# A change to a kernel

A Trainium2 kernel in raw Bass. Each change is traced through the code before it is run; then its result is given, and at the end why.

## The inputs

From the reference program:

~~~python
kernel_name = 'mk_hybrid_d1_jaxref_r4_762c19'
~~~

The reference program's inputs, by name, type and shape:

~~~text
L0_attn_a_x: float32 [8, 512, 256]
L0_attn_a_W_in: float32 [256, 1160]
L0_attn_a_W_out: float32 [512, 256]
L0_attn_a_dt_bias: float32 [8]
L0_attn_a_A_log: float32 [8]
L0_attn_a_D_skip: float32 [8]
L0_attn_a_norm_weight: float32 [512]
L0_attn_b_Wq: float32 [256, 256]
L0_attn_b_Wk: float32 [256, 256]
L0_attn_b_Wv: float32 [256, 256]
L0_attn_b_Wb: float32 [256, 8]
L0_attn_b_ln_w: float32 [256]
L0_attn_b_ln_b: float32 [256]
L0_ffn_w1_w: float32 [1024, 256]
L0_ffn_w1_s: float32 [1024]
L0_ffn_w2_w: float32 [1024, 256]
L0_ffn_w2_s: float32 [1024]
L0_ffn_h1_w: float32 [1024, 1024]
L0_ffn_h1_s: float32 [1024]
L0_ffn_h2_w: float32 [1024, 1024]
L0_ffn_h2_s: float32 [1024]
L0_ffn_w3_w: float32 [256, 1024]
L0_ffn_w3_s: float32 [256]
~~~

## The kernel

This version passes the check below. Parts that the changes do not touch are left out, as marked.

~~~python
from contextlib import ExitStack
import concourse.bass as bass
from concourse import mybir
F32 = mybir.dt.float32
F32R = mybir.dt.float32r
BF16 = mybir.dt.bfloat16
ALU = mybir.AluOpType
ACT = mybir.ActivationFunctionType
AX = mybir.AxisListType
P = 128
B, L, D = 8, 512, 256
NT = L // P
SLOTS = 3
EPS = 1e-5
H, HP, N = 8, 64, 64
DI = H * HP
PAIRS = 16
W_IN = 2 * DI + 2 * N + H
DH, HD = 8, 32
BLK = 32
NB = P // BLK
G = 2
W_QKVB = 3 * D + DH
HID = 1024
KT = HID // P
TOK = 256
UNITS = L // TOK
SLICES = KT + KT // 2 + KT // 2 + 1 + 1
HSLICES = KT + KT // 2 + KT // 2
SSM_STEPS = 8
D1_STEPS, SUB_STEPS, D2_STEPS = 5, 16, 3 + 2 * NB
SUB0 = D1_STEPS * NT
D20 = SUB0 + SUB_STEPS
def spread(shares):
    unit = [(1, 4)] * KT + [(0.5, 8)] * (2 * KT) + [(1, 1)] + [(0.5, 8)] * 2
    parts = unit * UNITS
    total, whole = sum(c for _, c in parts), sum(shares)
    plan, spent, due, i = [], 0, 0, 0
    for share in shares:
        due += share * total / whole
        done = 0
        while i < len(parts) and spent + parts[i][1] / 2 <= due + 1e-6:
            done += parts[i][0]
            spent += parts[i][1]
            i += 1
        plan.append(done)
    plan[-1] += sum(p for p, _ in parts[i:])
    return plan
SSM_PLAN = spread([1, 4, 5, 3, 2, 3, 1, 0] * NT)
DELTA_PLAN = spread([2, 4, 2, 2, 1] * NT + [1] * (SUB_STEPS - 1) + [6] + ([1, 1] + [1.2] * (2 * NB) + [1]) * NT)
assert sum(SSM_PLAN) == sum(DELTA_PLAN) == UNITS * SLICES
PI = 3.141592653589793
TWO_PI_HI = 6.28125
TWO_PI_LO = 2 * PI - TWO_PI_HI
MAGIC = 1.5 * 2.0 ** 23
PI_SAFE = 3.1415925
FAR = 30000.0
class Signal:
    def __init__(self, handle, per_batch, credit=0):
        self.handle, self.per_batch, self.credit = handle, per_batch, credit
    def at(self, b, n):
        return b * self.per_batch + (n + self.credit)
class Own:
    def __init__(self, eng, sem):
        self.eng, self.sem, self.n = eng, sem, 0
    def restart(self):
        self.eng.sem_clear(self.sem)
        self.n = 0
    def __call__(self, ins):
        self.n += 1
        ins.then_inc(self.sem, 1)
        self.eng.wait_ge(self.sem, self.n)
class Steps:
    def __init__(self, steps):
        self.steps = steps
        self.next = next(steps, None)
    def before(self, position):
        while self.next is not None and self.next < position:
            self.next = next(self.steps, None)
def window(attention, ffn, plan):
    att, mlp, done = Steps(attention), Steps(ffn), 0
    for step, slices in enumerate(plan):
        att.before(step + 1)
        done += slices
        mlp.before(done)
def alone(stage):
    for _ in stage:
        pass
def bcast(ap, axis, n):
    shape = list(ap.unsqueeze(axis).shape)
    shape[axis] = n
    return ap.unsqueeze(axis).broadcast_to(shape)
def hybrid_kernel(nc, x_in, w_in, w_out, dt_bias, a_log, d_skip, norm_w, wqkvb, ln_w, ln_b,
                  w1, w1s, w2, w2s, h1, h1s, h2, h2s, w3, w3s, a_scr, t_scr, out):
    with ExitStack() as ctx:
        def sb(name, shape, dt=F32):
            return ctx.enter_context(nc.sbuf_tensor(name, shape, dt))
        def sem(name):
            return ctx.enter_context(nc.semaphore(name))
# ... lines 100 to 113 left out
        lnw_row = sb("lnw_row", [P, D])
        lnb_row = sb("lnb_row", [P, D])
# ... lines 116 to 137 left out
        fmv = sb("fmv", [P, NT, 2])
# ... lines 139 to 152 left out
        with ExitStack() as ssm:
            def sa(name, shape, dt=F32):
                return ssm.enter_context(nc.sbuf_tensor(name, shape, dt))
# ... lines 156 to 192 left out
        with ExitStack() as dl:
            def sd(name, shape, dt=F32):
                return dl.enter_context(nc.sbuf_tensor(name, shape, dt))
# ... lines 196 to 206 left out
            dve_ = sd("dve_", [P, 1])
            drs = sd("drs", [P, 1])
            with ExitStack() as d1:
                def s1_(name, shape):
                    return d1.enter_context(nc.sbuf_tensor(name, shape, F32))
                q_sb = s1_("q_sb", [P, D])
                k_sb = s1_("k_sb", [P, DH, HD])
                sig = s1_("sig", [P, D + DH])
                beta = sig[:, D:]
                ksq = s1_("ksq", [P, DH, HD])
                kT = s1_("kT", [P, G, P])
                kqpad = s1_("kqpad", [P, 2, 4, P])
                bmask = ksq
                amv = q_sb[:].rearrange("p (h i) -> p h i", h=DH)
            with ExitStack() as d2:
                def s2_(name, shape):
                    return d2.enter_context(nc.sbuf_tensor(name, shape, F32))
                au = s2_("au", [P, BLK, BLK])
                prod = s2_("prod", [P, BLK * BLK])
            with ExitStack() as d3:
                def s3_(name, shape):
                    return d3.enter_context(nc.sbuf_tensor(name, shape, F32))
                tbd = s3_("tbd", [P, DH, P])
                pbd = s3_("pbd", [P, DH, P])
                u_sb = s3_("u_sb", [P, DH, HD])
                w_sb = s3_("w_sb", [P, DH, HD])
                wT = s3_("wT", [P, G, P])
                sbd = xTd
                on = xnd
        F = [ctx.enter_context(nc.psum_tensor(f"F{i}", [P, 512], F32)) for i in range(4)]
        Q = [ctx.enter_context(nc.psum_tensor(f"Q{i}", [P, 512], F32)) for i in range(4)]
        w_dma = sem("w_dma")
        wd_dma = sem("wd_dma")
        wr_dma = sem("wr_dma")
        dve_own, act_own, pool_own = sem("dve_own"), sem("act_own"), sem("pool_own")
        pool_gate = sem("pool_gate")
# ... lines 243 to 249 left out
        d_stats, d_rstd = Signal(sem("d_stats"), UNITS), Signal(sem("d_rstd"), UNITS)
        f_stats, f_rstd = Signal(sem("f_stats"), UNITS), Signal(sem("f_rstd"), UNITS)
        a_xn = Signal(sem("a_xn"), NT)
        a_xTp = Signal(sem("a_xTp"), NT)
# ... lines 254 to 291 left out
        d_clear = Signal(sem("d_clear"), 2)
# ... lines 293 to 315 left out
        d_tst = Signal(sem("d_tst"), 16)
        d_tbd = Signal(sem("d_tbd"), NT * NB * 16)
        d_pbd = Signal(sem("d_pbd"), NT)
        d_uwp = Signal(sem("d_uwp"), NT)
        d_uwc = Signal(sem("d_uwc"), NT)
        d_wTp = Signal(sem("d_wTp"), NT)
        d_wT = Signal(sem("d_wT"), NT)
        d_ws = Signal(sem("d_ws"), NT * NB)
        d_u = Signal(sem("d_u"), NT * NB)
        d_sp = Signal(sem("d_sp"), NT * NB)
        d_s = Signal(sem("d_s"), NT * NB)
        d_o = Signal(sem("d_o"), NT)
        d_ost = Signal(sem("d_ost"), NT)
        d_ors = Signal(sem("d_ors"), NT)
        d_done = Signal(sem("d_done"), NT)
        x_v = x_in.rearrange("(b t p) d -> p b t d", p=P, t=NT)
        o_v = out.rearrange("(b t p) d -> p b t d", p=P, t=NT)
        a_store = a_scr.rearrange("t c h i j -> t c i h j")
        a_load = a_scr.rearrange("t c h i j -> (t c h) (i j)")
        t_store = t_scr.rearrange("t c h j i -> (t c h) (j i)")
        t_load = t_scr.rearrange("t c h j i -> t c j h i")
        block = ctx.enter_context(nc.Block())
        def ffn_dst(j):
            if j < KT:
                return hA_hi[:, j:j + 1, :], hA_lo[:, j:j + 1, :], 1
            if j < KT + KT // 2:
                k = 2 * (j - KT)
                return hB_hi[:, k:k + 2, :], hB_lo[:, k:k + 2, :], 2
            k = 2 * (j - KT - KT // 2)
            return hA_hi[:, k:k + 2, :], hA_lo[:, k:k + 2, :], 2
        XT_SLICE, W3_SLICE = HSLICES, HSLICES + 1
        def bank_of(s):
            return F[(s + 1) % 4]
        @block.sync
        def _(sp):
# ... lines 351 to 353 left out
            for dst, src in ((s1_sb, w1s), (s2_sb, w2s), (sh1_sb, h1s), (sh2_sb, h2s), (nw_sb, norm_w)):
                sp.dma_start(dst[:], src).then_inc(w_dma, 16)
            for dst, src in ((w3s_row, w3s), (lnw_row, ln_w), (lnb_row, ln_b), (bias_row, dt_bias),
                             (a_row, a_log), (d_row, d_skip)):
                sp.dma_start(dst[:], src.partition_broadcast(P)).then_inc(w_dma, 16)
            sp.dma_start(wqkvb_sb[:], wqkvb.rearrange("(k p) n -> p k n", p=P)).then_inc(wd_dma, 16)
            def x_dram(ap, b):
                return ap[:, b] if isinstance(b, int) else ap[:, bass.ds(b, 1)].squeeze(1)
            def x_slot(b):
                return x_sb[:, b % SLOTS] if isinstance(b, int) else x_sb[:, bass.ds(sp.snap(b % SLOTS), 1)].squeeze(1)
            def load(b):
                sp.dma_start(x_slot(b), x_dram(x_v, b)).then_inc(x_loaded.handle, 16)
            def store(b):
                sp.wait_ge(x_final.handle, x_final.at(b, 1))
                sp.dma_start(x_dram(o_v, b), x_slot(b)).then_inc(x_stored.handle, 16)
            def delta(b):
                for t in range(NT):
                    sp.wait_ge(d_am.handle, d_am.at(b, t + 1))
                    for c in range(NB):
                        sp.dma_start(a_store[t, c], amv[BLK * c:BLK * (c + 1)]).then_inc(d_ast.handle, 16)
                sp.wait_ge(d_ast.handle, d_ast.at(b, NT * NB * 16))
                sp.dma_start(au[:].rearrange("p i j -> p (i j)"), a_load).then_inc(d_aun.handle, 16)
                sp.wait_ge(d_inv.handle, d_inv.at(b, 1))
                sp.dma_start(t_store, ti[:].rearrange("p j i -> p (j i)")).then_inc(d_tst.handle, 16)
                sp.wait_ge(d_tst.handle, d_tst.at(b, 16))
                sp.wait_ge(d_clear.handle, d_clear.at(b, 2))
                for t in range(NT):
                    if t:
# ... lines 382 to 399 left out
        def _(pool):
# ... lines 401 to 404 left out
            def select(out_, in_, pattern, op, fill, mult, base=0):
                own(pool.affine_select(out=out_, in_=in_, pattern=pattern, compare_op=op, fill=fill,
                                       base=base, channel_multiplier=mult))
# ... lines 408 to 429 left out
            def rsqrt(ready, value, dst, var, src, done):
                pool.wait_ge(ready.handle, value)
                pool.sem_inc(pool_gate, 1)
                own(pool.tensor_scalar(var, src, EPS, None, ALU.add))
                pool.tensor_tensor(dst, var, neg_half[:, 0:dst.shape[1]], ALU.pow).then_inc(done.handle, 1)
            def rsqrt_delta(p_seq, u):
                s = slice(2 * u, 2 * u + 2)
                rsqrt(d_stats, d_stats.at(p_seq, u + 1), drstd[:, s], dve2[:, s], dmv2[:, s, 1], d_rstd)
            def rsqrt_ssm(b):
                rsqrt(a_stats, a_stats.at(b, 1), rstd[:], ve[:], mv[:, :, 1], a_rstd)
            def rsqrt_ffn(p, u):
                s = slice(2 * u, 2 * u + 2)
                rsqrt(f_stats, f_stats.at(p, u + 1), frstd[:, s], fve[:, s], fmv[:, s, 1], f_rstd)
            def ffn(p, b, final):
                for u in range(UNITS):
                    for j in range(HSLICES):
                        yield u * SLICES + j + 0.5
                        n = u * HSLICES + j
                        pool.wait_ge(f_hi.handle, f_hi.at(p, n + 1))
                        hi, lo, w = ffn_dst(j)
                        pool.tensor_tensor(lo, hid[:, n % 2, 0:w, :], hi.bitcast(F32),
                                           ALU.subtract).then_inc(f_lo.handle, 1)
                    yield u * SLICES + W3_SLICE + 0.5
                    if not final:
                        rsqrt_delta(b, u)
            def ssm_stage(b, p):
                yield 0
                own(pool.memset(cT[:], 0.0))
                own(pool.memset(hst[:], 0.0))
                own(pool.memset(phase[:], 0.0))
                pool.sem_inc(a_clear.handle, 1)
                for t in range(NT):
                    yield SSM_STEPS * t + 2
                    pool.wait_ge(a_zx.handle, a_zx.at(b, t + 1))
                    pool.wait_ge(a_sumc.handle, a_sumc.at(b, t + 1))
                    pool.tensor_tensor(xdt[:], xs[:], bcast(dta[:, 0, :], 2, HP), ALU.mult)
                    pool.tensor_tensor(xD[:], xs[:], bcast(d_row[:], 2, HP), ALU.mult)
                    pool.wait_ge(a_dec.handle, a_dec.at(b, t + 1))
                    own(pool.tensor_tensor(wrow[:], decays[:, 2, :], dta[:, 0, :], ALU.mult))
                    pool.tensor_tensor(wx[:], xs[:], bcast(wrow[:], 2, HP), ALU.mult).then_inc(a_wx.handle, 1)
                    yield SSM_STEPS * t + 5
                    pool.wait_ge(a_ysq.handle, a_ysq.at(b, t + 1))
                    pool.sem_inc(pool_gate, 1)
                    own(pool.tensor_scalar(yve[:], yss[:], 1.0 / DI, EPS, ALU.mult, ALU.add))
                    pool.tensor_tensor(yrstd[:], yve[:], neg_half[:, 0:1], ALU.pow).then_inc(a_yr.handle, 1)
                    yield SSM_STEPS * t + 7
                    if t % 2:
                        rsqrt_ffn(p, t // 2)
            def delta_stage(b, p, next_ssm=True):
                yield 0
                own(pool.memset(kqpad[:], 0.0))
                own(pool.memset(ti[:], 0.0))
                own(pool.affine_select(out=ti[:], in_=ti[:], pattern=[[1, BLK], [-1, BLK]],
                                       compare_op=ALU.not_equal, fill=1.0, base=0, channel_multiplier=0))
                pool.sem_inc(d_clear.handle, 1)
                for t in range(NT):
                    yield D1_STEPS * t + 1
                    pool.wait_ge(d_ss.handle, d_ss.at(b, t + 1))
                    pool.tensor_tensor(rn[:], srow[:], neg_half[:], ALU.pow).then_inc(d_rn.handle, 1)
                    pool.wait_ge(d_beta.handle, d_beta.at(b, t + 1))
                    pool.tensor_tensor(bmask[:], bcast(smask[:], 1, DH), bcast(beta, 2, BLK),
                                       ALU.mult).then_inc(d_bm.handle, 1)
                yield D20 - 1
                pool.wait_ge(d_inv.handle, d_inv.at(b, 1))
                pool.sem_inc(pool_gate, 1)
                own(pool.memset(tbd[:], 0.0))
                own(pool.memset(sbd[:], 0.0))
                own(pool.memset(pbd[:], 0.0))
                pool.sem_inc(d_clear.handle, 1)
                for t in range(NT):
                    yield D20 + D2_STEPS * t + 1
                    if t:
                        pool.wait_ge(d_o.handle, d_o.at(b, t))
                        pool.sem_inc(pool_gate, 1)
                    own(pool.memset(pool_pad[:], 0.0))
                    for c in range(NB):
                        s = slice(BLK * c, BLK * (c + 1))
                        own(pool.tensor_copy(pbd[s, :, s], pc[s, t]))
                    pool.sem_inc(d_pbd.handle, 1)
                    yield D20 + D2_STEPS * t + D2_STEPS - 1
                    if t == NT - 1 and next_ssm:
                        rsqrt_ssm(b + 2)
                    rsqrt(d_ost, d_ost.at(b, t + 1), drs[:], dve_[:], dmv[:, 1:2], d_ors)
                    if t % 2:
                        rsqrt_ffn(p, t // 2)
            own.restart()
            rsqrt_ssm(0)
            alone(ssm_stage(0, 0))
            rsqrt_ssm(1)
            window(ssm_stage(1, 1), ffn(0, 0, False), SSM_PLAN)
            with pool.Fori(1, B - 1) as b:
                own.restart()
                window(delta_stage(b - 1, 2 * b), ffn(2 * b - 1, b, False), DELTA_PLAN)
                window(ssm_stage(b + 1, 2 * b + 1), ffn(2 * b, b - 1, True), SSM_PLAN)
            own.restart()
            window(delta_stage(B - 2, 2 * B - 2, False), ffn(2 * B - 3, B - 1, False), DELTA_PLAN)
            window(delta_stage(B - 1, 2 * B - 1, False), ffn(2 * B - 2, B - 2, True), DELTA_PLAN)
            alone(ffn(2 * B - 1, B - 1, True))
        @block.scalar
        def _(act):
# ... lines 530 to 534 left out
            def xt_high(p, s):
                act.wait_ge(f_ps.handle, f_ps.at(p, s + 1))
                act.copy(xf_hi[:].rearrange("p t k n -> p (t k n)"), bank_of(s)[:]).then_inc(f_xhi.handle, 1)
            def ffn(p, b, more=True):
                for u in range(UNITS):
                    s0 = u * SLICES
# ... lines 541 to 558 left out
            def ssm_stage(b, p):
                for t in range(NT):
                    yield SSM_STEPS * t
                    act.wait_ge(a_xTp.handle, a_xTp.at(b, t + 1))
                    act.copy(xT[:].rearrange("p k n -> p (k n)"), Q[0][:, 0:D]).then_inc(a_xT.handle, 1)
                    yield SSM_STEPS * t + 1
                    nc.scalar.preload_act_table_set("natural_log_exp_and_others")
                    act.wait_ge(a_dtv.handle, a_dtv.at(b, t + 1))
                    own(act.activation(dtab[:], dtv[:], ACT.Abs))
                    own(act.activation(dte[:], dtab[:], ACT.Exp, scale=-1.0))
                    act.activation(dtl[:], dte[:], ACT.Ln, bias=1.0).then_inc(a_soft.handle, 1)
                    act.copy(bc[:].rearrange("p k n -> p (k n)"), Q[3][:, 0:2 * N])
                    act.copy(xs[:].rearrange("p k n -> p (k n)"), Q[2][:])
                    own(act.activation(sz[:], Q[1][:], ACT.Silu))
                    act.sem_inc(a_zx.handle, 1)
                    act.copy(hat[:, :, :, 2 * PAIRS:N], bcast(bc[:, :, 2 * PAIRS:N], 2, H)).then_inc(a_flat.handle, 1)
                    yield SSM_STEPS * t + 2
                    act.wait_ge(a_ang.handle, a_ang.at(b, t + 1))
                    own(act.activation(anga[:], angr[:], ACT.Abs))
                    act.activation(sinT[:], angr[:], ACT.Sin)
                    act.activation(cosT[:], anga[:], ACT.Sin, scale=-1.0, bias=half_pi[:]).then_inc(a_trig.handle, 1)
                    nc.scalar.preload_act_table_set("natural_log_exp_and_others")
                    act.activation(decays[:].rearrange("p k h -> p (k h)"), sums[:, 16:40], ACT.Exp,
                                   scale=-1.0).then_inc(a_dec.handle, 1)
                    act.wait_ge(a_segp.handle, a_segp.at(b, t + 1))
                    act.activation(seg[:, 0:4, :].rearrange("p h t -> p (h t)"), Q[1][:], ACT.Exp, scale=-1.0)
                    act.activation(seg[:, 4:8, :].rearrange("p h t -> p (h t)"), Q[2][:], ACT.Exp,
                                   scale=-1.0).then_inc(a_exp.handle, 1)
                    yield SSM_STEPS * t + 3
                    act.wait_ge(a_hatT.handle, a_hatT.at(b, t + 1))
                    act.copy(bT[:].rearrange("p k n -> p (k n)"), Q[3][:]).then_inc(a_bT.handle, 1)
                    yield SSM_STEPS * t + 5
                    act.wait_ge(a_yv.handle, a_yv.at(b, t + 1))
                    act.activation(yT[:].rearrange("p k n -> p (k n)"), y[:].rearrange("p h d -> p (h d)"),
                                   ACT.Square, accum_out=yss[:]).then_inc(a_ysq.handle, 1)
                    yield SSM_STEPS * t + 6
                    act.wait_ge(a_ysq.handle, a_ysq.at(b, t + 1))
                    act.wait_ge(a_yTp.handle, a_yTp.at(b, t + 1))
                    act.copy(yT[:].rearrange("p k n -> p (k n)"), Q[3][:]).then_inc(a_yT.handle, 1)
            def pads(g, t):
                for h in range(2):
                    s = slice(HD * h, HD * (h + 1))
                    act.copy(kqpad[s, 0, h, :], kT[s, g])
                    last = act.copy(kqpad[s, 1, h, :], qT[s, t, g])
                return last
            def delta_stage(b, p, next_ssm=True):
                for t in range(NT):
                    yield D1_STEPS * t
                    act.wait_ge(d_xTp.handle, d_xTp.at(b, t + 1))
                    act.copy(xTd[:].rearrange("p k n -> p (k n)"), Q[0][:, 0:D]).then_inc(d_xT.handle, 1)
                    yield D1_STEPS * t + 1
                    act.wait_ge(d_proj.handle, d_proj.at(b, t + 1))
                    act.activation(ksq[:].rearrange("p h d -> p (h d)"), Q[1][:, D:2 * D], ACT.Square)
                    act.copy(k_sb[:].rearrange("p h d -> p (h d)"), Q[1][:, D:2 * D])
                    act.activation(sig[:], Q[2][:, 0:D + DH], ACT.Tanh, scale=0.5).then_inc(d_qkv.handle, 1)
                    if t:
                        act.wait_ge(d_ast.handle, d_ast.at(b, t * NB * 16))
                    act.copy(q_sb[:], Q[1][:, 0:D]).then_inc(d_q.handle, 1)
                    yield D1_STEPS * t + 2
                    act.wait_ge(d_kqT.handle, d_kqT.at(b, t + 1))
                    act.copy(qT[:, t].rearrange("p g n -> p (g n)"), Q[3][:, 0:D])
                    own(act.copy(kT[:].rearrange("p g n -> p (g n)"), Q[3][:, D:2 * D]))
                    act.sem_inc(d_kqc.handle, 1)
                    pads(0, t).then_inc(d_padA.handle, 1)
                    yield D1_STEPS * t + 3
                    act.wait_ge(d_gram.handle, d_gram.at(b, 2 * t + 1))
                    pads(1, t).then_inc(d_pad2A.handle, 1)
                for t in range(NT):
                    yield D20 + D2_STEPS * t
                    act.wait_ge(d_uwp.handle, d_uwp.at(b, t + 1))
                    uwp = Q[1][:].rearrange("p (h k d) -> p k h d", h=DH, k=2)
                    act.copy(w_sb[:], uwp[:, 1])
                    act.copy(u_sb[:], uwp[:, 0]).then_inc(d_uwc.handle, 1)
                    yield D20 + D2_STEPS * t + 1
                    act.wait_ge(d_wTp.handle, d_wTp.at(b, t + 1))
                    act.copy(wT[:].rearrange("p g n -> p (g n)"), Q[1][:, 0:D]).then_inc(d_wT.handle, 1)
            own.restart()
            alone(ssm_stage(0, 0))
            xt_high(0, -1)
            window(ssm_stage(1, 1), ffn(0, 0), SSM_PLAN)
            with act.Fori(1, B - 1) as b:
                own.restart()
                window(delta_stage(b - 1, 2 * b), ffn(2 * b - 1, b), DELTA_PLAN)
                window(ssm_stage(b + 1, 2 * b + 1), ffn(2 * b, b - 1), SSM_PLAN)
            own.restart()
            window(delta_stage(B - 2, 2 * B - 2, False), ffn(2 * B - 3, B - 1), DELTA_PLAN)
            window(delta_stage(B - 1, 2 * B - 1, False), ffn(2 * B - 2, B - 2), DELTA_PLAN)
            alone(ffn(2 * B - 1, B - 1, False))
        @block.vector
        def _(dve):
# ... lines 649 to 655 left out
            def x_slot(b):
                if isinstance(b, int):
                    return x_sb[:, b % SLOTS]
                return x_sb[:, bass.ds(dve.snap(b % SLOTS), 1)].squeeze(1)
            def ssm_stats(b):
                dve.wait_ge(x_loaded.handle, x_loaded.at(b, 16))
                x = x_slot(b)
                for t in range(NT):
                    last = dve.bn_stats(bst[:, t, :], x[:, t, :])
                own(last)
                for t in range(NT):
                    last = dve.bn_aggr(mv[:, t, :], bst[:, t, :])
                last.then_inc(a_stats.handle, 1)
            def unit_stats(x, t, means, done):
                for i in range(2):
                    last = dve.bn_stats(fbst[:, i, :], x[:, t + i, :])
                own(last)
                for i in range(2):
                    last = dve.bn_aggr(means[:, t + i, :], fbst[:, i, :])
                last.then_inc(done.handle, 1)
            def normed(dst, x, t, mean, dev):
                return dve.tensor_scalar(dst, x[:, t, :], mean[:, t, 0:1], dev[:, t:t + 1],
                                         ALU.subtract, ALU.mult)
            def norm_unit(p, x, u):
                dve.wait_ge(f_rstd.handle, f_rstd.at(p, u + 1))
                normed(xnf[:, 0, :], x, 2 * u, fmv, frstd)
                normed(xnf[:, 1, :], x, 2 * u + 1, fmv, frstd).then_inc(f_xn.handle, 1)
            def xt_low(p, s, p_to, u):
                dve.wait_ge(f_xhi.handle, f_xhi.at(p_to, u + 1))
                dve.tensor_tensor(xf_lo[:].rearrange("p t k n -> p (t k n)"), bank_of(s)[:],
                                  xf_hi[:].rearrange("p t k n -> p (t k n)").bitcast(F32),
                                  ALU.subtract).then_inc(f_xlo.handle, 1)
                dve.wait_ge(f_xlo.handle, f_xlo.at(p_to, u + 1))
                dve.sem_inc(f_free.handle, 1)
# ... lines 690 to 731 left out
            def ssm_stage(b, p):
                yield 0
                x = x_slot(b)
                for t in range(NT):
# ... lines 736 to 741 left out
                    dve.wait_ge(a_proj.handle, a_proj.at(b, t + 1))
                    dve.tensor_tensor(dtv[:], Q[3][:, 2 * N:2 * N + H], bias_row[:], ALU.add).then_inc(a_dtv.handle, 1)
                    dve.wait_ge(a_soft.handle, a_soft.at(b, t + 1))
                    own(dve.scalar_tensor_tensor(dta[:, 0, :], dtv[:], 0.0, dtl[:], ALU.max, ALU.add))
# ... lines 746 to 771 left out
                    dve.tensor_tensor(rot[:, :, :, 0], r1, r2, ALU.add)
                    dve.tensor_tensor(rot[:, :, :, 1], r3, r4, ALU.subtract).then_inc(a_hat.handle, 1)
                    yield SSM_STEPS * t + 3
                    dve.wait_ge(a_hatT.handle, a_hatT.at(b, t + 1))
# ... lines 776 to 807 left out
            def pads(g, t):
                for h in range(2, 4):
                    s = slice(HD * h, HD * (h + 1))
                    dve.tensor_copy(kqpad[s, 0, h, :], kT[s, g])
                    last = dve.tensor_copy(kqpad[s, 1, h, :], qT[s, t, g])
                return last
            def delta_stage(b, p, next_ssm=True):
                yield 0
                x = x_slot(b)
                for t in range(NT):
                    yield D1_STEPS * t
                    if t == 0:
                        dve.wait_ge(d_rstd.handle, d_rstd.at(b, UNITS))
                        normed(xnd[:], x, t, dmv2, drstd).then_inc(d_xn.handle, 1)
                        dve.wait_ge(d_clear.handle, d_clear.at(b, 1))
                    yield D1_STEPS * t + 1
                    dve.wait_ge(d_qkv.handle, d_qkv.at(b, t + 1))
# ... lines 825 to 839 left out
                    pads(0, t).then_inc(d_padV.handle, 1)
                    yield D1_STEPS * t + 3
                    dve.wait_ge(d_gram.handle, d_gram.at(b, 2 * t + 1))
                    pads(1, t).then_inc(d_pad2V.handle, 1)
                    yield D1_STEPS * t + 4
                    dve.wait_ge(d_gram.handle, d_gram.at(b, 2 * t + 2))
                    dve.wait_ge(d_bm.handle, d_bm.at(b, t + 1))
# ... lines 847 to 850 left out
                    own(dve.tensor_tensor(pc[:, t].rearrange("p (g h) i -> p g h i", g=G), gram[:, 1],
                                          umask[:].unsqueeze(1).unsqueeze(1).broadcast_to([P, G, 4, BLK]), ALU.mult))
                    dve.sem_inc(d_pc.handle, 1)
                for i in range(1, BLK):
                    yield SUB0 + (i - 1) // 2
                    if i == 1:
                        dve.wait_ge(d_aun.handle, d_aun.at(b, 16))
                    pr = prod[:, 0:i * i].rearrange("p (c j) -> p c j", c=i)
                    own(dve.tensor_tensor(pr, ti[:, 0:i, 0:i], bcast(au[:, i, 0:i], 1, i), ALU.mult))
                    own(dve.tensor_reduce(ti[:, 0:i, i], pr, AX.X, ALU.add, negate=True))
                dve.sem_inc(d_inv.handle, 1)
                for t in range(NT):
                    yield D20 + D2_STEPS * t
                    if t == 0:
                        dve.wait_ge(d_clear.handle, d_clear.at(b, 2))
                    dve.wait_ge(d_uwc.handle, d_uwc.at(b, t + 1))
                    for c in range(NB):
                        n = t * NB + c
                        s = slice(BLK * c, BLK * (c + 1))
                        yield D20 + D2_STEPS * t + 2 + 2 * c
                        dve.wait_ge(d_ws.handle, d_ws.at(b, n + 1))
                        us = u_sb[s].rearrange("p h d -> p (h d)")
                        dve.scalar_tensor_tensor(us, Q[0][s, 0:D], -1.0, us, ALU.mult,
                                                 ALU.add).then_inc(d_u.handle, 1)
                        yield D20 + D2_STEPS * t + 3 + 2 * c
                        dve.wait_ge(d_sp.handle, d_sp.at(b, n + 1))
                        for g in range(G):
                            last = dve.tensor_tensor(sbd[:, g, :].rearrange("p (h d) -> p h d", h=4),
                                                     Q[3][:, g * P:(g + 1) * P].rearrange("p (h d) -> p h d", h=4),
                                                     bcast(bdmask[:], 2, HD), ALU.mult)
                        last.then_inc(d_s.handle, 1)
                    yield D20 + D2_STEPS * t + D2_STEPS - 1
                    if t == NT - 1 and next_ssm:
                        ssm_stats(b + 2)
                    dve.wait_ge(d_o.handle, d_o.at(b, t + 1))
                    own(dve.bn_stats(dbst[:], Q[2][:, 0:D]))
                    dve.bn_aggr(dmv[:], dbst[:]).then_inc(d_ost.handle, 1)
                    dve.wait_ge(d_ors.handle, d_ors.at(b, t + 1))
                    own(dve.tensor_scalar(on[:], Q[2][:, 0:D], dmv[:, 0:1], drs[:], ALU.subtract, ALU.mult))
                    dve.sem_inc(d_done.handle, 1)
                    own(dve.tensor_tensor(on[:], on[:], lnw_row[:], ALU.mult))
                    own(dve.tensor_tensor(on[:], on[:], lnb_row[:], ALU.add))
                    own(dve.tensor_tensor(x[:, t, :], x[:, t, :], on[:], ALU.add))
                    if t % 2:
                        unit_stats(x, t - 1, fmv, f_stats)
            own.restart()
            ssm_stats(0)
            alone(ssm_stage(0, 0))
            ssm_stats(1)
            norm_unit(0, x_slot(0), 0)
            xt_low(0, -1, 0, 0)
            window(ssm_stage(1, 1), ffn(0, 0, False, 1), SSM_PLAN)
            with dve.Fori(1, B - 1) as b:
                own.restart()
                window(delta_stage(b - 1, 2 * b), ffn(2 * b - 1, b, False, b - 1), DELTA_PLAN)
                window(ssm_stage(b + 1, 2 * b + 1), ffn(2 * b, b - 1, True, b + 1), SSM_PLAN)
            own.restart()
            window(delta_stage(B - 2, 2 * B - 2, False), ffn(2 * B - 3, B - 1, False, B - 2), DELTA_PLAN)
            window(delta_stage(B - 1, 2 * B - 1, False), ffn(2 * B - 2, B - 2, True, B - 1), DELTA_PLAN)
            alone(ffn(2 * B - 1, B - 1, True))
        @block.tensor
        def _(pe):
# ... lines 913 to 915 left out
            def bank(p, s):
                pe.wait_ge(f_free.handle, f_free.at(p, s - 3))
                return bank_of(s)
            def xt(p, s, p_to, u):
                pe.wait_ge(f_xn.handle, f_xn.at(p_to, u + 1))
                ps = bank(p, s)
                for t in range(2):
                    for k in range(2):
                        o = (2 * t + k) * P
                        last = pe.transpose(ps[:, o:o + P], xnf[:, t, k * P:(k + 1) * P], ident[:])
                last.then_inc(f_ps.handle, 1)
            def ffn(p, b, more=True):
                for u in range(UNITS):
                    s0 = u * SLICES
# ... lines 930 to 969 left out
                    for t in range(2):
                        if t:
                            yield s0 + W3_SLICE + 0.5
                        for k in range(KT):
                            if t == 0:
                                pe.wait_ge(f_lo.handle, f_lo.at(p, n0 + KT + KT // 2 + k // 2 + 1))
                            for part in (hA_hi, hA_lo):
                                last = pe.matmul(ps[:, t * D:(t + 1) * D], part[:, k, t * P:(t + 1) * P], w3_sb[:, k, :],
                                                 start=(k == 0 and part is hA_hi), stop=(k == KT - 1 and part is hA_lo))
                    last.then_inc(f_ps.handle, 1 if u + 1 < UNITS or more else 2)
            def ssm_stage(b, p):
                for t in range(NT):
# ... lines 982 to 1000 left out
                    pe.matmul(kinds[:, 1], ones[:], both, start=True, stop=True)
                    pe.matmul(Q[0][:, 32:40], stri[:], dta[:, 1, :], start=True, stop=True).then_inc(a_sums.handle, 1)
                    pe.wait_ge(a_zx.handle, a_zx.at(b, t + 1))
                    for h in range(H):
# ... lines 1005 to 1052 left out
            def delta_stage(b, p, next_ssm=True):
                for t in range(NT):
# ... lines 1055 to 1067 left out
                    last.then_inc(d_proj.handle, 1)
                    yield D1_STEPS * t + 2
                    pe.wait_ge(d_kn.handle, d_kn.at(b, t + 1))
                    pe.wait_ge(d_q.handle, d_q.at(b, t + 1))
# ... lines 1072 to 1077 left out
                    for g in range(G):
                        yield D1_STEPS * t + 3 + g
                        padA, padV = ((d_padA, d_padV), (d_pad2A, d_pad2V))[g]
                        pe.wait_ge(padA.handle, padA.at(b, t + 1))
                        pe.wait_ge(padV.handle, padV.at(b, t + 1))
                        for c in range(NB):
                            s = slice(BLK * c, BLK * (c + 1))
                            last = pe.matmul(Q[1][s, g * 256:(g + 1) * 256].rearrange("p (k i) -> p k i", k=8),
                                             kT[:, g, s], kqpad[:, :, :, s].rearrange("p k h i -> p (k h) i"),
                                             start=True, stop=True)
                        last.then_inc(d_gram.handle, 1)
                for t in range(NT):
                    yield D20 + D2_STEPS * t
                    pe.wait_ge(d_tbd.handle, d_tbd.at(b, (t + 1) * NB * 16))
                    for h in range(DH):
                        last = pe.matmul(Q[1][:, h * 64:(h + 1) * 64], tbd[:, h, :],
                                         uw[:, t, h].rearrange("p k d -> p (k d)"), start=True, stop=True)
                    last.then_inc(d_uwp.handle, 1)
                    yield D20 + D2_STEPS * t + 1
                    pe.wait_ge(d_uwc.handle, d_uwc.at(b, t + 1))
                    wf = w_sb[:].rearrange("p h d -> p (h d)")
                    for g in range(G):
                        last = pe.transpose(Q[1][:, g * P:(g + 1) * P], wf[:, g * P:(g + 1) * P], ident[:])
                    last.then_inc(d_wTp.handle, 1)
                    for c in range(NB):
                        n = t * NB + c
                        s = slice(BLK * c, BLK * (c + 1))
                        yield D20 + D2_STEPS * t + 2 + 2 * c
                        if c == 0:
                            pe.wait_ge(d_wT.handle, d_wT.at(b, t + 1))
                            if t:
                                pe.wait_ge(d_done.handle, d_done.at(b, t))
                        if n:
                            pe.wait_ge(d_s.handle, d_s.at(b, n))
                        for g in range(G):
                            last = pe.matmul(Q[0][s, g * P:(g + 1) * P], wT[:, g, s], sbd[:, g, :],
                                             start=True, stop=True)
                        last.then_inc(d_ws.handle, 1)
                        for g in range(G):
                            pe.matmul(Q[2][s, g * P:(g + 1) * P], qT[:, t, g, s], sbd[:, g, :],
                                      start=(g == 0), stop=False, skip_group_check=True)
                        yield D20 + D2_STEPS * t + 3 + 2 * c
                        pe.wait_ge(d_u.handle, d_u.at(b, n + 1))
                        for g in range(G):
                            last = pe.matmul(Q[3][:, g * P:(g + 1) * P],
                                             kn[s, t].rearrange("p h d -> p (h d)")[:, g * P:(g + 1) * P],
                                             u_sb[s].rearrange("p h d -> p (h d)")[:, g * P:(g + 1) * P],
                                             start=(n == 0 and g == 0), stop=(n == NT * NB - 1),
                                             skip_group_check=True)
                        last.then_inc(d_sp.handle, 1)
                    yield D20 + D2_STEPS * t + D2_STEPS - 1
                    pe.wait_ge(d_pbd.handle, d_pbd.at(b, t + 1))
                    for h in range(DH):
                        last = pe.matmul(Q[2][:, h * HD:(h + 1) * HD], pbd[:, h, :], u_sb[:, h, :],
                                         start=False, stop=True, skip_group_check=True)
                    last.then_inc(d_o.handle, 1)
            alone(ssm_stage(0, 0))
            xt(0, -1, 0, 0)
            pe.wait_ge(wr_dma, 16 * 5)
            pe.wait_ge(wd_dma, 16)
            window(ssm_stage(1, 1), ffn(0, 0), SSM_PLAN)
            with pe.Fori(1, B - 1) as b:
                window(delta_stage(b - 1, 2 * b), ffn(2 * b - 1, b), DELTA_PLAN)
                window(ssm_stage(b + 1, 2 * b + 1), ffn(2 * b, b - 1), SSM_PLAN)
            window(delta_stage(B - 2, 2 * B - 2, False), ffn(2 * B - 3, B - 1), DELTA_PLAN)
            window(delta_stage(B - 1, 2 * B - 1, False), ffn(2 * B - 2, B - 2), DELTA_PLAN)
            alone(ffn(2 * B - 1, B - 1, False))
def kernel(**inputs):
    import numpy as np
# ... lines 1147 to 1149 left out
    def flat(v):
        return np.ascontiguousarray(v)
    def column(v, k):
        return flat(v.reshape(k, P).T)
    arrays = {
        "x": flat(a["L0_attn_a_x"].reshape(B * L, D)),
# ... lines 1156 to 1176 left out
    args = [nc.dram_tensor(f"{k}_dram", v.shape, F32, kind="ExternalInput").ap() for k, v in arrays.items()]
    a_scr = nc.dram_tensor("a_scr", (NT, NB, DH, BLK, BLK), F32, kind="Internal").ap()
    t_scr = nc.dram_tensor("t_scr", (NT, NB, DH, BLK, BLK), F32, kind="Internal").ap()
    out = nc.dram_tensor("out_dram", (B * L, D), F32, kind="ExternalOutput").ap()
# ... lines 1181 to 1184 left out
~~~

## The check

Each version is built for the chip and then run in the instruction-level simulator with its race detector on. The run must end, and the outputs must be finite and agree with the reference within bounds. A version can fail by a data race, a semaphore race, a deadlock, NaN or inf, wrong values, a read of memory that it has not written, or a refusal by the build. The simulator fills memory that was never written with NaN and refuses most reads of bytes that still belong to an earlier tile.

## Change 1, to the kernel above

~~~diff
--- before.py
+++ after.py
@@ -28,9 +28,10 @@
 SLICES = KT + KT // 2 + KT // 2 + 1 + 1
 HSLICES = KT + KT // 2 + KT // 2
 SSM_STEPS = 8
-D1_STEPS, SUB_STEPS, D2_STEPS = 5, 16, 3 + 2 * NB
+D1_STEPS, SUB_STEPS, D2_STEPS = 5, 16, 2 * NB + 1
 SUB0 = D1_STEPS * NT
-D20 = SUB0 + SUB_STEPS
+D20 = SUB0 + SUB_STEPS + 2
+U_AHEAD, WT_AHEAD = 3, 5
 def spread(shares):
     unit = [(1, 4)] * KT + [(0.5, 8)] * (2 * KT) + [(1, 1)] + [(0.5, 8)] * 2
     parts = unit * UNITS
@@ -46,8 +47,8 @@
         plan.append(done)
     plan[-1] += sum(p for p, _ in parts[i:])
     return plan
-SSM_PLAN = spread([1, 4, 5, 3, 2, 3, 1, 0] * NT)
-DELTA_PLAN = spread([2, 4, 2, 2, 1] * NT + [1] * (SUB_STEPS - 1) + [6] + ([1, 1] + [1.2] * (2 * NB) + [1]) * NT)
+SSM_PLAN = spread([1, 4, 8.7, 3, 2, 3, 1, 0] * NT)
+DELTA_PLAN = spread([2.8, 4, 2, 2, 1] * NT + [1] * 8 + [1] * (SUB_STEPS - 9) + [6] + [2, 1] + ([1.2, 1.2] * NB + [2]) * NT)
 assert sum(SSM_PLAN) == sum(DELTA_PLAN) == UNITS * SLICES
 PI = 3.141592653589793
 TWO_PI_HI = 6.28125
@@ -228,9 +229,10 @@
                     return d3.enter_context(nc.sbuf_tensor(name, shape, F32))
                 tbd = s3_("tbd", [P, DH, P])
                 pbd = s3_("pbd", [P, DH, P])
-                u_sb = s3_("u_sb", [P, DH, HD])
                 w_sb = s3_("w_sb", [P, DH, HD])
-                wT = s3_("wT", [P, G, P])
+                tif = ti[:].rearrange("p j i -> p (j i)")
+                u_sb = [s3_("u_sb", [P, DH, HD])[:], tif[:, 0:D].rearrange("p (h d) -> p h d", h=DH)]
+                wT = [s3_("wT", [P, G, P])[:], tif[:, D:2 * D].rearrange("p (g n) -> p g n", g=G)]
                 sbd = xTd
                 on = xnd
         F = [ctx.enter_context(nc.psum_tensor(f"F{i}", [P, 512], F32)) for i in range(4)]
@@ -334,6 +336,10 @@
         a_load = a_scr.rearrange("t c h i j -> (t c h) (i j)")
         t_store = t_scr.rearrange("t c h j i -> (t c h) (j i)")
         t_load = t_scr.rearrange("t c h j i -> t c j h i")
+        def uw_step(t):
+            return D20 + D2_STEPS * (t - 1) + U_AHEAD if t else D20 - 2
+        def wt_step(t):
+            return D20 + D2_STEPS * (t - 1) + WT_AHEAD if t else D20 - 1
         block = ctx.enter_context(nc.Block())
         def ffn_dst(j):
             if j < KT:
@@ -497,7 +503,7 @@
                 own(pool.memset(pbd[:], 0.0))
                 pool.sem_inc(d_clear.handle, 1)
                 for t in range(NT):
-                    yield D20 + D2_STEPS * t + 1
+                    yield D20 + D2_STEPS * t
                     if t:
                         pool.wait_ge(d_o.handle, d_o.at(b, t))
                         pool.sem_inc(pool_gate, 1)
@@ -506,12 +512,13 @@
                         s = slice(BLK * c, BLK * (c + 1))
                         own(pool.tensor_copy(pbd[s, :, s], pc[s, t]))
                     pool.sem_inc(d_pbd.handle, 1)
+                    if t == 2:
+                        rsqrt_ffn(p, 0)
                     yield D20 + D2_STEPS * t + D2_STEPS - 1
                     if t == NT - 1 and next_ssm:
                         rsqrt_ssm(b + 2)
                     rsqrt(d_ost, d_ost.at(b, t + 1), drs[:], dve_[:], dmv[:, 1:2], d_ors)
-                    if t % 2:
-                        rsqrt_ffn(p, t // 2)
+                rsqrt_ffn(p, 1)
             own.restart()
             rsqrt_ssm(0)
             alone(ssm_stage(0, 0))
@@ -624,14 +631,14 @@
                     act.wait_ge(d_gram.handle, d_gram.at(b, 2 * t + 1))
                     pads(1, t).then_inc(d_pad2A.handle, 1)
                 for t in range(NT):
-                    yield D20 + D2_STEPS * t
+                    yield uw_step(t)
                     act.wait_ge(d_uwp.handle, d_uwp.at(b, t + 1))
                     uwp = Q[1][:].rearrange("p (h k d) -> p k h d", h=DH, k=2)
                     act.copy(w_sb[:], uwp[:, 1])
-                    act.copy(u_sb[:], uwp[:, 0]).then_inc(d_uwc.handle, 1)
-                    yield D20 + D2_STEPS * t + 1
+                    act.copy(u_sb[t % 2], uwp[:, 0]).then_inc(d_uwc.handle, 1)
+                    yield wt_step(t)
                     act.wait_ge(d_wTp.handle, d_wTp.at(b, t + 1))
-                    act.copy(wT[:].rearrange("p g n -> p (g n)"), Q[1][:, 0:D]).then_inc(d_wT.handle, 1)
+                    act.copy(wT[t % 2].rearrange("p g n -> p (g n)"), Q[1][:, 0:D]).then_inc(d_wT.handle, 1)
             own.restart()
             alone(ssm_stage(0, 0))
             xt_high(0, -1)
@@ -859,20 +866,31 @@
                     own(dve.tensor_tensor(pr, ti[:, 0:i, 0:i], bcast(au[:, i, 0:i], 1, i), ALU.mult))
                     own(dve.tensor_reduce(ti[:, 0:i, i], pr, AX.X, ALU.add, negate=True))
                 dve.sem_inc(d_inv.handle, 1)
-                for t in range(NT):
-                    yield D20 + D2_STEPS * t
-                    if t == 0:
-                        dve.wait_ge(d_clear.handle, d_clear.at(b, 2))
-                    dve.wait_ge(d_uwc.handle, d_uwc.at(b, t + 1))
+                def normed_o(t):
+                    dve.wait_ge(d_ors.handle, d_ors.at(b, t + 1))
+                    own(dve.tensor_scalar(on[:], Q[2][:, 0:D], dmv[:, 0:1], drs[:], ALU.subtract, ALU.mult))
+                    dve.sem_inc(d_done.handle, 1)
+                    own(dve.tensor_tensor(on[:], on[:], lnw_row[:], ALU.mult))
+                    own(dve.tensor_tensor(on[:], on[:], lnb_row[:], ALU.add))
+                    own(dve.tensor_tensor(x[:, t, :], x[:, t, :], on[:], ALU.add))
+                    if t % 2:
+                        unit_stats(x, t - 1, fmv, f_stats)
+                for t in range(NT):
                     for c in range(NB):
                         n = t * NB + c
                         s = slice(BLK * c, BLK * (c + 1))
-                        yield D20 + D2_STEPS * t + 2 + 2 * c
+                        yield D20 + D2_STEPS * t + 2 * c
+                        if c == 0:
+                            if t == 0:
+                                dve.wait_ge(d_clear.handle, d_clear.at(b, 2))
+                            dve.wait_ge(d_uwc.handle, d_uwc.at(b, t + 1))
                         dve.wait_ge(d_ws.handle, d_ws.at(b, n + 1))
-                        us = u_sb[s].rearrange("p h d -> p (h d)")
+                        us = u_sb[t % 2][s].rearrange("p h d -> p (h d)")
                         dve.scalar_tensor_tensor(us, Q[0][s, 0:D], -1.0, us, ALU.mult,
                                                  ALU.add).then_inc(d_u.handle, 1)
-                        yield D20 + D2_STEPS * t + 3 + 2 * c
+                        if c == 0 and t:
+                            normed_o(t - 1)
+                        yield D20 + D2_STEPS * t + 2 * c + 1
                         dve.wait_ge(d_sp.handle, d_sp.at(b, n + 1))
                         for g in range(G):
                             last = dve.tensor_tensor(sbd[:, g, :].rearrange("p (h d) -> p h d", h=4),
@@ -885,14 +903,7 @@
                     dve.wait_ge(d_o.handle, d_o.at(b, t + 1))
                     own(dve.bn_stats(dbst[:], Q[2][:, 0:D]))
                     dve.bn_aggr(dmv[:], dbst[:]).then_inc(d_ost.handle, 1)
-                    dve.wait_ge(d_ors.handle, d_ors.at(b, t + 1))
-                    own(dve.tensor_scalar(on[:], Q[2][:, 0:D], dmv[:, 0:1], drs[:], ALU.subtract, ALU.mult))
-                    dve.sem_inc(d_done.handle, 1)
-                    own(dve.tensor_tensor(on[:], on[:], lnw_row[:], ALU.mult))
-                    own(dve.tensor_tensor(on[:], on[:], lnb_row[:], ALU.add))
-                    own(dve.tensor_tensor(x[:, t, :], x[:, t, :], on[:], ALU.add))
-                    if t % 2:
-                        unit_stats(x, t - 1, fmv, f_stats)
+                normed_o(NT - 1)
             own.restart()
             ssm_stats(0)
             alone(ssm_stage(0, 0))
@@ -1086,49 +1097,67 @@
                                              kT[:, g, s], kqpad[:, :, :, s].rearrange("p k h i -> p (k h) i"),
                                              start=True, stop=True)
                         last.then_inc(d_gram.handle, 1)
-                for t in range(NT):
-                    yield D20 + D2_STEPS * t
+                def form_uw(t):
                     pe.wait_ge(d_tbd.handle, d_tbd.at(b, (t + 1) * NB * 16))
+                    if t:
+                        pe.wait_ge(d_wT.handle, d_wT.at(b, t))
                     for h in range(DH):
                         last = pe.matmul(Q[1][:, h * 64:(h + 1) * 64], tbd[:, h, :],
                                          uw[:, t, h].rearrange("p k d -> p (k d)"), start=True, stop=True)
                     last.then_inc(d_uwp.handle, 1)
-                    yield D20 + D2_STEPS * t + 1
+                def transpose_w(t):
                     pe.wait_ge(d_uwc.handle, d_uwc.at(b, t + 1))
                     wf = w_sb[:].rearrange("p h d -> p (h d)")
                     for g in range(G):
                         last = pe.transpose(Q[1][:, g * P:(g + 1) * P], wf[:, g * P:(g + 1) * P], ident[:])
                     last.then_inc(d_wTp.handle, 1)
+                def query(t, c):
+                    s = slice(BLK * c, BLK * (c + 1))
+                    for g in range(G):
+                        pe.matmul(Q[2][s, g * P:(g + 1) * P], qT[:, t, g, s], sbd[:, g, :],
+                                  start=(g == 0), stop=False, skip_group_check=True)
+                yield uw_step(0)
+                form_uw(0)
+                yield wt_step(0)
+                transpose_w(0)
+                for t in range(NT):
                     for c in range(NB):
                         n = t * NB + c
                         s = slice(BLK * c, BLK * (c + 1))
-                        yield D20 + D2_STEPS * t + 2 + 2 * c
+                        step = D20 + D2_STEPS * t + 2 * c
+                        yield step
                         if c == 0:
                             pe.wait_ge(d_wT.handle, d_wT.at(b, t + 1))
-                            if t:
-                                pe.wait_ge(d_done.handle, d_done.at(b, t))
                         if n:
                             pe.wait_ge(d_s.handle, d_s.at(b, n))
                         for g in range(G):
-                            last = pe.matmul(Q[0][s, g * P:(g + 1) * P], wT[:, g, s], sbd[:, g, :],
+                            last = pe.matmul(Q[0][s, g * P:(g + 1) * P], wT[t % 2][:, g, s], sbd[:, g, :],
                                              start=True, stop=True)
                         last.then_inc(d_ws.handle, 1)
-                        for g in range(G):
-                            pe.matmul(Q[2][s, g * P:(g + 1) * P], qT[:, t, g, s], sbd[:, g, :],
-                                      start=(g == 0), stop=False, skip_group_check=True)
-                        yield D20 + D2_STEPS * t + 3 + 2 * c
+                        if c:
+                            query(t, c)
+                        yield step + 1
+                        if c == 0:
+                            if t:
+                                pe.wait_ge(d_done.handle, d_done.at(b, t))
+                            query(t, c)
                         pe.wait_ge(d_u.handle, d_u.at(b, n + 1))
                         for g in range(G):
                             last = pe.matmul(Q[3][:, g * P:(g + 1) * P],
                                              kn[s, t].rearrange("p h d -> p (h d)")[:, g * P:(g + 1) * P],
-                                             u_sb[s].rearrange("p h d -> p (h d)")[:, g * P:(g + 1) * P],
+                                             u_sb[t % 2][s].rearrange("p h d -> p (h d)")[:, g * P:(g + 1) * P],
                                              start=(n == 0 and g == 0), stop=(n == NT * NB - 1),
                                              skip_group_check=True)
                         last.then_inc(d_sp.handle, 1)
+                        if t + 1 < NT:
+                            if step + 1 == uw_step(t + 1):
+                                form_uw(t + 1)
+                            if step + 1 == wt_step(t + 1):
+                                transpose_w(t + 1)
                     yield D20 + D2_STEPS * t + D2_STEPS - 1
                     pe.wait_ge(d_pbd.handle, d_pbd.at(b, t + 1))
                     for h in range(DH):
-                        last = pe.matmul(Q[2][:, h * HD:(h + 1) * HD], pbd[:, h, :], u_sb[:, h, :],
+                        last = pe.matmul(Q[2][:, h * HD:(h + 1) * HD], pbd[:, h, :], u_sb[t % 2][:, h, :],
                                          start=False, stop=True, skip_group_check=True)
                     last.then_inc(d_o.handle, 1)
             alone(ssm_stage(0, 0))
~~~

### Trace

1. Hunks in order.
 - Constants: D2_STEPS goes 11 to 9, D20 goes 36 to 38, and U_AHEAD and WT_AHEAD are added.
 - Plans: shares of SSM_PLAN and DELTA_PLAN are altered.
 - SBUF: `u_sb` and `wT` become pairs whose second halves live in `ti`; `w_sb` moves ahead of them.
 - `uw_step` and `wt_step` are new.
 - pool: the pbd step moves to D20+9t; `rsqrt_ffn` moves to t == 2 and to the end.
 - scalar: u/w copies go at `uw_step(t)`, wT copies at `wt_step(t)`, slot t % 2, bank Q[1].
 - vector: `normed_o(t-1)` is deferred into tile t, chunk 0; Q[2], d_ors, d_done, f_stats.
 - tensor: `form_uw`, `transpose_w` and `query` are split out; Q[1], Q[2], d_wT, d_done.
 Parts of ffn, delta (sync), delta_stage, ssm_stage and kernel are left out.

2. Plan lengths. DELTA_PLAN has 20 + 8 + 7 + 1 + 2 + 4·9 = 74 entries. The last stage step is 38 + 27 + 8 = 73, so every yield lies inside the plan. The sub-stage uses steps 20 + 0..15, that is 20..35. `uw_step(0)` = 36, `wt_step(0)` = 37, and the first chunk is at 38.

3. Lifetime of `ti`. Does u_sb[1] overwrite `ti` before it is stored? Scalar writes u_sb[1] after d_uwp for t = 1. Tensor raises that after `d_tbd.at(b, 32·4)`. The sync queue passes `sp.wait_ge(d_tst.handle, d_tst.at(b, 16))` before its tile loop, so the store out of `ti` has finished. For the next delta batch, pool's `own(pool.memset(ti[:], 0.0))` follows pool's own wait on d_ost for t = 3. Vector raises that after `d_o.at(b, 4)`, which tensor raises on the last read of u_sb[1]. Ordered both ways. Columns 0:256 and 256:512 lie inside `ti`'s 1024.

4. Slot reuse. u_sb[0] is rewritten for t = 2 after d_uwp(3), issued by tensor in tile 1. The last reader of u_sb[0], the pbd matmul of tile 0, precedes it on tensor, and the tensor engine page has matmuls completing in program order. wT[0] is rewritten after d_wTp(3), also past tile 0's reads. `w_sb` for t+1 is written after d_uwp(t+1), issued behind `transpose_w(t)`.

5. Bank Q[1]. `form_uw(t)` overwrites the bank from which scalar copied wT. The new `pe.wait_ge(d_wT.handle, d_wT.at(b, t))` closes that. `transpose_w` waits d_uwc. With U_AHEAD = 3, step + 1 = base + 2c + 1 equals base + 3 at c = 1, and base + 5 at c = 2, so both calls do fire once per tile.

6. Bank Q[2]. `query(t, 0)` overwrites what `normed_o(t-1)` reads; tensor waits `d_done.at(b, t)` first. Vector reaches `normed_o` after raising d_u for chunk 0, which waits only for d_uwc and d_ws, so there is no circle. Pool's rsqrt on d_ost for t-1 comes at step D20 + 9(t-1) + 8, one step before.

7. f_rstd. Pool at t == 2 waits f_stats unit 0; vector raises it in `normed_o(1)` at tile 2, chunk 0, step 56. Vector got d_ors(2) from pool at step 55. No circle among the stages themselves.

8. The moved start. Which steps gate the first `form_uw(0)`? Tensor at step 36 waits `d_tbd.at(b, 64)`. The tbd loads come after `sp.wait_ge(d_clear.handle, d_clear.at(b, 2))`. Which load line raises d_tbd is left out, but the wait printed before that tile loop gates it. The second d_clear increment is pool's, after the line `yield D20 - 1`, which the diff does not touch. D20 is now 38, so pool clears at step 37; before, it was 35 with tensor at 36. Tensor therefore waits at step 36 for something pool does at step 37.

9. Is that harmless? `window` runs `att.before(step + 1)` and then `mlp.before(done)`. Pool reaches step 37's clear only after all its ffn work below done(36). Tensor blocked at step 36 has run ffn work only below done(35). Whether a slice falls between decides the matter, so the plan is computed.

10. Costs per unit: 8·4 + 16·8 + 1 + 2·8 = 177; total 354. Shares: 4·11.8 = 47.2, then 15 ones and 6 give 68.2, then 2 and 1 give 71.2, then 4·11.6 gives 117.6. The factor is 354/117.6 = 3.0102.
 - After step 35: due = 68.2·3.0102 = 205.3.
 - After step 36: due = 70.2·3.0102 = 211.3.
 The second unit starts at 177. Its part k (k = 0..7, cost 4) is taken when 177 + 4k + 2 ≤ due. At 205.3, k ≤ 6, so seven parts and done(35) = 18 + 7 = 25. At 211.3, k = 7 needs 207 and is taken; the next part needs 209 + 4 = 213 and is not. So done(36) = 26, and plan[36] = 1.

11. Pool at the end of step 36 runs `mlp.before(26)`. Its position `u * SLICES + j + 0.5` for u = 1, j = 7 is 25.5, below 26. It waits `f_hi.at(p, 24)`, n = 23.

12. Who raises f_hi 24? That is slice 7 of unit 1, whose matmul tensor issues and whose result another engine rounds. Tensor is stuck inside attention step 36 after `mlp.before(25)`, which runs positions strictly below 25. Scalar is stuck there too, at `uw_step(0)` = 36 on `d_uwp.at(b, 1)`. The tensor and scalar yields for hidden slices are left out. The printed yields `s0 + W3_SLICE + 0.5` and pool's `+ j + 0.5` put slice j in [s0 + j, s0 + j + 1), and `spread` counts one per such slice. By that numbering slice 7 is at 25 or later and has not been issued.

13. The circle: tensor step 36 waits d_tbd; d_tbd needs d_clear 2; pool needs f_hi 24 before it; f_hi 24 needs tensor's slice at position 25, behind tensor step 36. No semaphore credit on f_hi is printed that loosens it. The old numbers (pool 35, tensor 36) had no such inversion. This is first met in the loop's first delta window, before any of the new buffers is used.

14. Weighing. The buffer, bank and handshake changes close. The inverted step of pool's clear against `uw_step(0)`, with one slice of plan between them, forecasts a standstill on every schedule. The remaining doubt is the unseen slice positions in tensor's and scalar's ffn: an issue position one slice early would dissolve it. The forecast is a deadlock.

Verdict before the run: it deadlocks (chance of passing: 20 in 100).

### Result

The version deadlocked.

~~~text
DeadlockException: Deadlock detected!
simulate(): machine quiescent with 40 timeline(s) still parked — deadlock:
  core 0 I-151: parked on SemWait { wait: SyncWait { sync_type: semaphore, id: 159, ant_name: Some("d_clear"), wait_mode: sem_ge_reg, wait_value: None, wait_reg: Some("SP_tmp_148") }, receive_overhead_ns: 0 }
  core 0 I-2223: parked on SemWait { wait: SyncWait { sync_type: semaphore, id: 186, ant_name: Some("d_uwp"), wait_mode: sem_ge_reg, wait_value: None, wait_reg: Some("Activation_tmp_1928") }, receive_overhead_ns: 8 }
  core 0 I-4534: parked on SemWait { wait: SyncWait { sync_type: semaphore, id: 156, ant_name: Some("f_act"), wait_mode: sem_ge_reg, wait_value: None, wait_reg: Some("DVE_tmp_4531") }, receive_overhead_ns: 11 }
  core 0 I-745: parked on SemWait { wait: SyncWait { sync_type: semaphore, id: 157, ant_name: Some("f_hi"), wait_mode: sem_ge_reg, wait_value: None, wait_reg: Some("Pool_tmp_742") }, receive_overhead_ns: 35 }
  core 0 I-8794: parked on SemWait { wait: SyncWait { sync_type: semaphore, id: 184, ant_name: Some("d_tbd"), wait_mode: sem_ge_reg, wait_value: None, wait_reg: Some("PE_tmp_8791") }, receive_overhead_ns: 29 }
[cut]
~~~

## Trying a fix

Steps 8 to 13 of the trace found it: PE on `d_tbd`, Activation on `d_uwp`, SP on `d_clear`, Pool on `f_hi` and DVE on `f_act` are the parked waits of that circle. The message is cut after these five. The clear must precede `uw_step(0)`, which `D20 - 1` no longer does.

~~~diff
--- before.py
+++ after.py
@@ -496,5 +496,5 @@
                     pool.tensor_tensor(bmask[:], bcast(smask[:], 1, DH), bcast(beta, 2, BLK),
                                        ALU.mult).then_inc(d_bm.handle, 1)
-                yield D20 - 1
+                yield uw_step(0) - 1
                 pool.wait_ge(d_inv.handle, d_inv.at(b, 1))
                 pool.sem_inc(pool_gate, 1)
~~~

Pool now clears at step 35, before its hidden slice at position 25.5. The `d_inv` it awaits is raised by vector in that same attention step, as in the passing kernel, so SP can load `tbd` for tensor's step 36. Later tiles wait only on earlier or acyclic same-step work. The remaining risk is a fault that the standstill hid, in left-out waits around `tbd` reloads or the halves in `ti`; the printed orders close. Chance of passing: 86 in 100.

The patched version passed the check.

The run bears out the order: pool's clear at step 35 lets tensor's `form_uw(0)` at 36 go ahead. The patch cures the fault and keeps every part of the change; no wait was added. "parked waits of that circle" goes too far for `f_act`: no step names it and its lines are left out, so its place there is likely. The `tbd` reload waits remain unseen, and the patched version was not run on a chip.

## Why change 1 failed

The deciding rule, order on each queue against semaphore waits, comes from the code: a clear that feeds tensor's first `tbd` matmul must not stand behind a slice that tensor has yet to issue. Before the change D20 was 36, so `yield D20 - 1` gave step 35 against tensor's 36. With the changed plan and the patch, pool at 35 has run ffn only up to done(34) = 21, fewer slices than the 25 that tensor has run at 36. The failing waits would hang a chip as well (not run).

The trace in hindsight. The two numbers that decided it hold: 70.2 · 3.0102 = 211.3 admits the part at 207 and not the one at 213, so done(36) = 26.

Step 12 rested on left-out ffn lines for the slice positions, and did not say which engine rounds the result; vector parked on `f_act` leaves that open. Step 8 left the line that raises `d_tbd` unseen. Step 4 miscounts once: for tile t+1 scalar waits for `d_uwp` at count t+2, not t+1; `form_uw(t+1)` raises that count behind `transpose_w(t)`, so the order it states holds. The result settles the doubt in step 14 as far as it matters: whatever tensor had issued, `f_hi` was not raised far enough to free pool. The patched version passed with only the yield before the clear moved, which agrees. That the standstill came in the first delta window, as step 13 says, is likely; the message does not name the trip.

To carry over. When a step constant such as `D20` is moved in a kernel that interleaves two streams by plan, recompute every yield written in terms of it, and check that where an engine's producing step falls after another engine's waiting step, no plan slice that the producer runs before it depends on work that the waiting engine issues only after its wait.
